# Gated recurrent mixing, normalisation and a two-expert-per-token feed-forward layer

A Trainium2 kernel in Tile, and a series of changes to it. Each change is traced through the code, then its result is given.

Sixteen blocks of 512 tokens pass through the twelve-stage generator `attention`, and the main loop interleaves the stages of up to four neighbouring blocks. Pool scatters each token's row twice, by expert, into DRAM; slots of 256 or 128 rows are then loaded on SP, run through the expert on PE, ACT and DVE, and scattered into `ys`, from which the combining functions add two rows per token, normalise and store. `manual_schedule` keeps PE, DVE, ACT and SP in code order, Tile adds the semaphores and slot waits, and `add_manual_dep` orders the DRAM rows. The sizes agree with the constants: `8 * n_blocks + 7` counts E - 1 = 7 partly filled slots, so E = 8; a `[P, 2, D]` tile fills one 2 KiB PSUM bank at D = 256; and `per` of four in `slot_first` makes NF a multiple of 4, here F = 512.

## The inputs

The reference program's inputs, by name, type and shape:

~~~text
L0_attn_x: float32 [2, 4096, 256]
L0_attn_sin: float32 [1024, 16]
L0_attn_cos: float32 [1024, 16]
L0_attn_decay: float32 [16, 2, 1]
L0_attn_Wq: float32 [256, 256]
L0_attn_Wv: float32 [256, 256]
L0_attn_Wo: float32 [256, 256]
L0_attn_Wg: float32 [256, 256]
L0_attn_ln_g: float32 [256]
L0_attn_ln_b: float32 [256]
L0_ffn_gate_W: float32 [256, 8]
L0_ffn_W1: float32 [8, 256, 512]
L0_ffn_b1: float32 [8, 512]
L0_ffn_W2: float32 [8, 512, 256]
L0_ffn_b2: float32 [8, 256]
~~~

## The kernel

This version passes the check below.

~~~python
from contextlib import ExitStack
import concourse.bass as bass
import concourse.tile as tile
from concourse import mybir
from concourse.bass import ds, ts
from concourse.masks import make_identity
from concourse._compat import with_exitstack
FP = mybir.dt.float32
I32 = mybir.dt.int32
AF = mybir.ActivationFunctionType
ALU = mybir.AluOpType
AX = mybir.AxisListType
P = 128
TB = 512
NT = TB // P
SL = 256
EPS = 1e-5
FEW = 5
LAG = 1
ENG = mybir.EngineType
IN_ORDER = {ENG.PE, ENG.DVE, ENG.Activation, ENG.SP}
SYNC = mybir.DependencyInfo(mybir.DependencyClass.Sync, mybir.DependencyReason.DATA)
GROUPS = (13, 3)
@with_exitstack
def kernel_body(
    ctx: ExitStack,
    tc: tile.TileContext,
    x: bass.AP,
    decay: bass.AP,
    wqT: bass.AP,
    wvT: bass.AP,
    wgT: bass.AP,
    woT: bass.AP,
    ln_g: bass.AP,
    ln_b: bass.AP,
    gate_w: bass.AP,
    w1: bass.AP,
    b1: bass.AP,
    w2: bass.AP,
    b2: bass.AP,
    out: bass.AP,
):
    nc = tc.nc
    B, L, D = x.shape
    H = decay.shape[0]
    E, _, F = w1.shape
    NC = D // P
    NF = F // P
    NB = B * L // TB
    BPS = L // TB
    DH = D // H
    assert sum(GROUPS) == NB
    xb = x.rearrange("b (n t p) d -> (b n) p t d", t=NT, p=P)
    ob = out.rearrange("b (n t p) d -> (b n) p t d", t=NT, p=P)
    const = ctx.enter_context(tc.tile_pool(name="const", bufs=1))
    ctx.enter_context(tc.manual_schedule(engines=IN_ORDER))
    work = ctx.enter_context(tc.tile_pool(name="work", bufs=2))
    small = ctx.enter_context(tc.tile_pool(name="small", bufs=2))
    slot = ctx.enter_context(tc.tile_pool(name="slot", bufs=2))
    ROW = D + 8
    KEPT = NC * F + D + NF + 1
    dram = ctx.enter_context(tc.tile_pool(name="dram", bufs=1, space=bass.MemoryType.DRAM))
    ps_a = ctx.enter_context(tc.tile_pool(name="ps_a", bufs=3, space=bass.MemoryType.PSUM))
    ps_y = ctx.enter_context(tc.tile_pool(name="ps_y", bufs=2, space=bass.MemoryType.PSUM))
    ps_s = ctx.enter_context(tc.tile_pool(name="ps_s", bufs=3, space=bass.MemoryType.PSUM))
    lam_col = const.tile([P, NC], FP, tag="lam_col", name="lam_col")
    x_tiles = {}
    def load_x(i):
        t = work.tile([P, NT, D], FP, tag="x", name=f"x_{i}", bufs=3)
        nc.sync.dma_start(out=t, in_=xb[i])
        x_tiles[i] = t
    def load_square(name, w):
        t = const.tile([P, NC, D], FP, tag=name, name=name)
        nc.scalar.dma_start(out=t, in_=w.rearrange("(c p) o -> p c o", p=P))
        return t
    load_x(0)
    lam_row = const.tile([1, H], FP, tag="lam_row", name="lam_row")
    nc.scalar.dma_start(out=lam_row, in_=decay[:, 1, :].rearrange("h x -> x h"))
    wv_sb = load_square("wv_sb", wvT)
    wg_sb = load_square("wg_sb", wgT)
    wq_sb = load_square("wq_sb", wqT)
    lng_sb = const.tile([P, NC], FP, tag="lng", name="lng_sb")
    nc.scalar.dma_start(out=lng_sb, in_=ln_g)
    lnb_sb = const.tile([P, NC], FP, tag="lnb", name="lnb_sb")
    nc.scalar.dma_start(out=lnb_sb, in_=ln_b)
    wo_sb = load_square("wo_sb", woT)
    gw_sb = const.tile([P, NC, E], FP, tag="gw", name="gw_sb")
    nc.scalar.dma_start(out=gw_sb, in_=gate_w.rearrange("(c p) e -> p c e", p=P))
    ident = const.tile([P, P], FP, tag="ident", name="ident")
    make_identity(nc, ident)
    ones = const.tile([P, P], FP, tag="ones", name="ones")
    nc.vector.memset(ones, 1.0)
    tri = const.tile([P, P], FP, tag="tri", name="tri")
    nc.gpsimd.affine_select(
        out=tri, in_=ones, compare_op=ALU.is_gt, fill=0.0, base=0,
        pattern=[[1, P]], channel_multiplier=-1,
    )
    half_neg = const.tile([P, NT, 1], FP, tag="half_neg", name="half_neg")
    nc.vector.memset(half_neg, -0.5)
    rank_sb = const.tile([P, NT, E], FP, tag="rank", name="rank_sb")
    for e in range(E):
        nc.vector.memset(rank_sb[:, :, e : e + 1], float(E - e))
    load_x(1)
    load_x(2)
    kept = const.tile([P, E, KEPT], FP, tag="kept", name="kept")
    w2_sb = const.tile([P, E, NF, D], FP, tag="w2_sb", name="w2_sb")
    for e in range(E):
        nc.vector.memset(kept[:, e, KEPT - 1 :], float(E - e))
    def keep(e, after):
        dma = nc.sync.dma_start(
            out=w2_sb[:, e, :, :], in_=w2[e].rearrange("(c p) d -> p c d", p=P)
        )
        if after is not None:
            tc.add_manual_dep(dma.ins, after, SYNC, reason="not all at once")
        at = 0
        for src, n in (
            (w1[e].rearrange("(c p) f -> p c f", p=P), NC),
            (b2[e : e + 1].partition_broadcast(P), 1),
            (b1[:, ts(e, NF)].unsqueeze(1), 1),
        ):
            size = n * src.shape[-1]
            nc.sync.dma_start(
                out=kept[:, e, at : at + size].rearrange("p (c f) -> p c f", c=n), in_=src
            )
            at += size
    nc.vector.tensor_scalar_mul(lng_sb, lng_sb, 0.5)
    nc.vector.tensor_scalar_mul(lnb_sb, lnb_sb, 0.5)
    MAXS = 21
    m_tab = const.tile([1, MAXS, E], FP, tag="m_tab", name="m_tab")
    nc.gpsimd.iota(m_tab, [[1, MAXS], [0, E]], base=0, channel_multiplier=0,
                   allow_small_or_imprecise_dtypes=True)
    e_tab = const.tile([1, MAXS, E], FP, tag="e_tab", name="e_tab")
    nc.gpsimd.iota(e_tab, [[0, MAXS], [1, E]], base=0, channel_multiplier=0,
                   allow_small_or_imprecise_dtypes=True)
    m_rows = const.tile([1, 4, E], FP, tag="m_rows", name="m_rows")
    nc.vector.tensor_scalar_mul(m_rows, m_tab[:, :4, :], float(SL))
    NONE = 2 * TB * max(GROUPS)
    zeros = const.tile([P, 1, D], FP, tag="zeros", name="zeros")
    nc.gpsimd.memset(zeros, 0.0)
    none = const.tile([P, 2 * E - 1, ROW - D], FP, tag="none", name="none")
    nc.gpsimd.iota(none, [[P, 2 * E - 1], [0, ROW - D]], base=NONE, channel_multiplier=1,
                   allow_small_or_imprecise_dtypes=True)
    nc.gpsimd.memset(none[:, :, 1:2], 0.0)
    def put_none(rows, k, n):
        rows = rows.rearrange("(n p) d -> p n d", p=P)
        return (
            nc.gpsimd.dma_start(out=rows[:, :, :D], in_=zeros.broadcast_to([P, n, D])),
            nc.gpsimd.dma_start(out=rows[:, :, D:], in_=none[:, k : k + n, :]),
        )
    no_rows = dram.tile([E * P, ROW], FP, tag="no_rows", name="no_rows")
    put_none(no_rows, 0, E)
    number = const.tile([P, NT, ROW - D], FP, tag="number", name="number")
    nc.gpsimd.iota(number, [[2 * P, NT], [0, ROW - D]], base=0, channel_multiplier=2,
                   allow_small_or_imprecise_dtypes=True)
    class Group:
        def __init__(self, k, n_blocks):
            self.k, self.n_blocks = k, n_blocks
            self.full = max(0, 4 * n_blocks - 7)
            self.rest = 8 * n_blocks + 7 - 2 * self.full
            assert self.rest <= MAXS
            self.cap = n_blocks * TB + P
            self.dump = E * self.cap
            rows = self.dump + (E - 1) * P
            self.xs = dram.tile([rows, ROW], FP, tag=f"xs_{k}", name=f"xs_{k}")
            self.ys = dram.tile(
                [NONE + (2 * E - 1) * P, D], FP, tag=f"ys_{k}", name=f"ys_{k}"
            )
            self.first = const.tile([P, E], FP, tag=f"first_{k}", name=f"first_{k}")
            nc.gpsimd.iota(self.first, [[self.cap, E]], base=0, channel_multiplier=0,
                           allow_small_or_imprecise_dtypes=True)
            self.base = self.first
            self.taken = const.tile([1, E], FP, tag=f"taken_{k}", name=f"taken_{k}")
            nc.vector.memset(self.taken, 0.0)
            self.filled = []
            self.stored = []
            self.dumps = const.tile([1, MAXS, 1], FP, tag=f"dumps_{k}", name=f"dumps_{k}")
            nc.vector.tensor_scalar(
                self.dumps, m_tab[:, :, 0:1], float(E - 1 - self.rest), 0.0, ALU.add, ALU.max
            )
            nc.vector.tensor_scalar(
                self.dumps, self.dumps, float(P), float(self.dump), ALU.mult, ALU.add
            )
            self.off = const.tile([1, MAXS, E], FP, tag=f"off_{k}", name=f"off_{k}")
            nc.vector.scalar_tensor_tensor(
                self.off, m_tab, float(P), self.dumps.broadcast_to([1, MAXS, E]),
                ALU.mult, ALU.subtract,
            )
        def put(self, dma):
            key = f"xs_{self.k}"
            tc.declare_no_dep(dma.ins, group=key, reason="rows of their own")
            tc.add_to_no_dep_group(key, dma.ins)
            self.filled.append(dma.ins.name)
        def put_none(self, row, e):
            self.put(nc.gpsimd.dma_start(out=self.xs[ds(row, P), :], in_=no_rows[ts(e, P), :]))
        def get(self, dma, writers):
            tc.add_to_no_dep_group(f"xs_{self.k}", dma.ins)
            for name in writers:
                tc.add_manual_dep(dma.ins, name, SYNC, reason="rows written before")
        def store(self, dma):
            key = f"ys_{self.k}"
            tc.declare_no_dep(dma.ins, group=key, reason="rows of their own")
            tc.add_to_no_dep_group(key, dma.ins)
            self.stored.append(dma.ins.name)
    groups = [Group(k, n) for k, n in enumerate(GROUPS)]
    for gr in groups:
        for dma in put_none(gr.xs[gr.dump :, :], E, E - 1):
            gr.put(dma)
    place = {}
    for gr in groups:
        for j in range(gr.n_blocks):
            place[len(place)] = (gr, j)
    def rstd_of(var, name):
        n = var.shape[1]
        r = small.tile([P, n, 1], FP, tag="rstd", name=f"rstd_{name}", bufs=4)
        nc.vector.tensor_scalar_add(r, var, EPS)
        nc.gpsimd.tensor_tensor(r, r, half_neg[:, :n, :], ALU.pow)
        return r
    def row_stats(src, name):
        mv = small.tile([P, NT, 2], FP, tag="mv", name=f"mv_{name}")
        for t in range(NT):
            st = small.tile([P, 6], FP, tag="bnst", name=f"bnst_{name}_{t}", bufs=4)
            nc.vector.bn_stats(st, src(t))
            nc.vector.bn_aggr(mv[:, t, :], st)
        return mv
    def normalise(dst, src, mv, r, name):
        less = small.tile([P, 2, 1], FP, tag="less2", name=f"less_{name}")
        nc.vector.scalar_tensor_tensor(
            less, mv[:, 2:, 0:1], -1.0, r[:, 2:, :], ALU.mult, ALU.mult
        )
        for t in range(2):
            nc.vector.tensor_scalar(
                dst[:, t, :], src(t), mv[:, t, 0:1], r[:, t, :], ALU.subtract, ALU.mult
            )
        for t in range(2, NT):
            nc.scalar.activation(
                dst[:, t, :], src(t), AF.Identity, bias=less[:, t - 2, :], scale=r[:, t, :]
            )
    def columns_of(src, dst, name):
        for c in range(NC):
            pt = ps_a.tile([P, TB], FP, tag="pa", name=f"pt_{name}_{c}")
            for t in range(NT):
                nc.tensor.transpose(pt[:, ts(t, P)], src[:, t, ts(c, P)], ident)
            nc.scalar.copy(dst[:, c, :], pt)
    def project(w, xT, o, name):
        ps = ps_a.tile([P, TB], FP, tag="pa", name=name)
        for c in range(NC):
            last = nc.tensor.matmul(
                ps, w[:, c, ts(o, P)], xT[:, c, :], start=(c == 0), stop=(c == NC - 1)
            )
        projected[0] = last.ins.name
        return ps
    projected = [None]
    states = {}
    x1s = {}
    slots = []
    def attention(i):
        x_t = x_tiles.pop(i)
        xT = work.tile([P, NC, TB], FP, tag="xT", name=f"xT_{i}")
        columns_of(x_t, xT, f"x_{i}")
        yield
        state = work.tile([P, NC, TB], FP, tag="state", name=f"state_{i}")
        for o in range(NC):
            v_ps = project(wv_sb, xT, o, f"v_{i}_{o}")
            first = i % BPS == 0
            nc.vector.tensor_tensor_scan(
                state[:, o, :],
                lam_col[:, o : o + 1].broadcast_to([P, TB]),
                v_ps,
                0.0 if first else states[i - 1][:, o, TB - 1 : TB],
                ALU.mult,
                ALU.add,
            )
        states[i] = state
        yield
        gate = work.tile([P, NC, TB], FP, tag="gate", name=f"gate_{i}")
        for o in range(NC):
            g_ps = project(wg_sb, xT, o, f"g_{i}_{o}")
            nc.scalar.activation(gate[:, o, :], g_ps, AF.Tanh, scale=0.5)
            nc.vector.scalar_tensor_tensor(
                gate[:, o, :], gate[:, o, :], 1.0, g_ps, ALU.add, ALU.mult
            )
        yield
        y = work.tile([P, NC, TB], FP, tag="y", name=f"y_{i}", bufs=1)
        for o in range(NC):
            q_ps = project(wq_sb, xT, o, f"q_{i}_{o}")
            nc.vector.tensor_tensor(y[:, o, :], q_ps, state[:, o, :], ALU.mult)
        yield
        yn = work.tile([P, NT, D], FP, tag="y", name=f"yn_{i}", bufs=1)
        yt = []
        for t2 in range(NT // 2):
            pt = ps_y.tile([P, 2, D], FP, tag="py", name=f"yt_{i}_{t2}")
            for u in range(2):
                for c in range(NC):
                    nc.tensor.transpose(
                        pt[:, u, ts(c, P)], y[:, c, ts(2 * t2 + u, P)], ident
                    )
            yt.append(pt)
        mv = row_stats(lambda t: yt[t // 2][:, t % 2, :], f"y{i}")
        r = rstd_of(mv[:, :, 1:2], f"y{i}")
        yield
        normalise(yn, lambda t: yt[t // 2][:, t % 2, :], mv, r, f"y{i}")
        yield
        yg = work.tile([P, NC, TB], FP, tag="yg", name=f"yg_{i}", bufs=1)
        for c in range(NC):
            pt = ps_a.tile([P, TB], FP, tag="pa", name=f"yc_{i}_{c}")
            for t in range(NT):
                nc.tensor.transpose(pt[:, ts(t, P)], yn[:, t, ts(c, P)], ident)
            nc.scalar.activation(
                yg[:, c, :], pt, AF.Identity,
                bias=lnb_sb[:, c : c + 1], scale=lng_sb[:, c : c + 1],
            )
            nc.vector.tensor_tensor(yg[:, c, :], yg[:, c, :], gate[:, c, :], ALU.mult)
        yield
        rr = work.tile([P, NT, ROW], FP, tag="x1", name=f"x1_{i}", bufs=3)
        nc.vector.tensor_scalar_add(rr[:, :, D:], number, float(2 * TB * place[i][1]))
        for t2 in range(NT // 2):
            o_ps = ps_a.tile([P, 2, D], FP, tag="pa", name=f"ao_{i}_{t2}")
            for u in range(2):
                for c in range(NC):
                    nc.tensor.matmul(
                        o_ps[:, u, :], yg[:, c, ts(2 * t2 + u, P)], wo_sb[:, c, :],
                        start=(c == 0), stop=(c == NC - 1),
                    )
            nc.vector.tensor_tensor(
                rr[:, 2 * t2 : 2 * t2 + 2, :D], o_ps, x_t[:, 2 * t2 : 2 * t2 + 2, :], ALU.add
            )
        x1 = rr
        mv = row_stats(lambda t: rr[:, t, :D], f"a{i}")
        r = rstd_of(mv[:, :, 1:2], f"a{i}")
        yield
        normalise(x1[:, :, :D], lambda t: rr[:, t, :D], mv, r, f"a{i}")
        x1s[i] = x1
        yield
        x1T = work.tile([P, NC, TB], FP, tag="x1T", name=f"x1T_{i}", bufs=1)
        columns_of(x1, x1T, f"x1_{i}")
        yield
        lg_ps = ps_a.tile([P, NT, E], FP, tag="pa", name=f"lg_{i}")
        for t in range(NT):
            for c in range(NC):
                nc.tensor.matmul(
                    lg_ps[:, t, :], x1T[:, c, ts(t, P)], gw_sb[:, c, :],
                    start=(c == 0), stop=(c == NC - 1),
                )
        def stat(name):
            return small.tile([P, NT, 1], FP, tag=name, name=f"{name}_{i}")
        def row(name):
            return small.tile([P, NT, E], FP, tag=name, name=f"{name}_{i}")
        def wide(s):
            return s.broadcast_to([P, NT, E])
        m = stat("m")
        nc.vector.tensor_reduce(m, lg_ps, AX.X, ALU.max)
        g = row("g")
        nc.vector.tensor_tensor(g, lg_ps, wide(m), ALU.subtract)
        nc.scalar.activation(g, g, AF.Exp)
        den = stat("den")
        nc.vector.tensor_reduce(den, g, AX.X, ALU.add)
        nc.vector.reciprocal(den, den)
        nc.vector.tensor_tensor(g, g, wide(den), ALU.mult)
        def largest(src, name, hot):
            top = stat(f"top{name}")
            nc.vector.tensor_reduce(top, src, AX.X, ALU.max)
            eq = row(f"eq{name}")
            nc.vector.tensor_tensor(eq, src, wide(top), ALU.is_equal)
            nc.vector.tensor_tensor(eq, eq, rank_sb, ALU.mult)
            best = stat(f"best{name}")
            nc.vector.tensor_reduce(best, eq, AX.X, ALU.max)
            nc.vector.tensor_tensor(hot, eq, wide(best), ALU.is_equal)
            return top, best
        hot = small.tile([P, 2, NT, E], FP, tag="hot", name=f"hot_{i}")
        top1, first = largest(g, "1", hot[:, 0])
        nc.vector.tensor_copy(x1[:, :, D + 1 : D + 2], first)
        rest = row("rest")
        nc.vector.scalar_tensor_tensor(rest, hot[:, 0], -2.0, g, ALU.mult, ALU.add)
        top2, _ = largest(rest, "2", hot[:, 1])
        tot = stat("tot")
        nc.vector.tensor_tensor(tot, top1, top2, ALU.add)
        nc.vector.tensor_scalar_add(tot, tot, 1e-8)
        nc.vector.reciprocal(tot, tot)
        second = x1[:, :, D + 3 : D + 4]
        nc.vector.tensor_tensor(second, top2, tot, ALU.mult)
        nc.vector.tensor_tensor(top1, top1, tot, ALU.mult)
        nc.vector.tensor_tensor(x1[:, :, D + 2 : D + 3], top1, second, ALU.subtract)
        gr, j = place[i]
        taken = row("took")
        nc.vector.tensor_tensor(taken, hot[:, 0], hot[:, 1], ALU.add)
        upto = small.tile([P, NT + 1, E], FP, tag="upto", name=f"upto_{i}")
        nc.vector.memset(upto[:, 0, :], 0.0)
        for t in range(NT):
            nc.vector.tensor_tensor(upto[:, t + 1, :], upto[:, t, :], taken[:, t, :], ALU.add)
        yield
        n_ps = ps_a.tile([P, NT + 1, E], FP, tag="pa", name=f"n_{i}")
        nc.tensor.matmul(n_ps, ones, upto, start=True, stop=False)
        nc.tensor.matmul(n_ps[:, :NT, :], tri, taken, start=False, stop=True)
        at = row("at")
        nc.vector.tensor_tensor(
            at, n_ps[:, :NT, :], gr.base.unsqueeze(1).broadcast_to([P, NT, E]), ALU.add
        )
        base = small.tile([P, E], FP, tag=f"base", name=f"base_{i}")
        nc.vector.tensor_tensor(base, n_ps[:, NT, :], gr.base, ALU.add)
        gr.base = base
        nc.vector.tensor_tensor(
            hot, hot, at.unsqueeze(1).broadcast_to([P, 2, NT, E]), ALU.mult
        )
        pos = small.tile([P, 2, NT, 1], I32, tag="pos", name=f"pos_{i}", bufs=3)
        with nc.allow_low_precision(reason="row numbers are whole and below 2 ** 24"):
            for k in range(2):
                nc.vector.tensor_reduce(pos[:, k], hot[:, k], AX.X, ALU.add)
        for t in range(NT):
            for k in range(2):
                gr.put(nc.gpsimd.indirect_dma_start(
                    out=gr.xs,
                    out_offset=bass.IndirectOffsetOnAxis(ap=pos[:, k, t, :], axis=0),
                    in_=x1s[i][:, t, :],
                    in_offset=None,
                ))
        schedule(gr, j)
        yield
    def schedule(gr, j):
        n = max(0, 4 * (j + 1) - 7) - max(0, 4 * j - 7)
        plan_slots(gr, f"{gr.k}_{j}", n, False)
        if j == gr.n_blocks - 1:
            ends = small.tile([1, E], I32, tag="s_ends", name=f"ends_{gr.k}")
            nc.vector.tensor_copy(ends, gr.base[:1, :])
            for e in range(E):
                row = nc.values_load(
                    ends[:, e : e + 1], engines=[ENG.Pool],
                    min_val=e * gr.cap, max_val=(e + 1) * gr.cap - P,
                )
                gr.put_none(row, e)
            plan_slots(gr, f"{gr.k}_rest", gr.rest, True)
    def plan_slots(gr, name, n, rest):
        if n == 0:
            return
        size = P if rest else SL
        def vec(tag, dtype=FP):
            return small.tile([1, E], dtype, tag=f"s_{tag}", name=f"{tag}_{name}")
        def tab(tag):
            return small.tile([1, MAXS, E], FP, tag=f"s_{tag}", name=f"{tag}_{name}")[:, :n, :]
        def wide(v):
            return v.unsqueeze(1).broadcast_to([1, n, E])
        rows = vec("rows", I32)
        nc.vector.scalar_tensor_tensor(
            rows, gr.base[:1, :], float(size - 1 if rest else 0), gr.first[:1, :],
            ALU.add, ALU.subtract,
        )
        full = vec("full", I32)
        nc.vector.tensor_single_scalar(
            full, rows, size.bit_length() - 1, ALU.logical_shift_right
        )
        if rest:
            nc.vector.tensor_scalar_mul(gr.taken, gr.taken, float(SL // P))
        free = vec("free")
        nc.vector.tensor_tensor(free, full, gr.taken, ALU.subtract)
        upto = vec("upto")
        nc.vector.tensor_tensor_scan(upto, ones[:1, :E], free, 0.0, ALU.mult, ALU.add)
        below = vec("below")
        nc.vector.tensor_tensor(below, upto, free, ALU.subtract)
        got = tab("got")
        nc.vector.tensor_tensor(got, wide(below), m_tab[:, :n, :], ALU.is_le)
        past = tab("past")
        nc.vector.tensor_tensor(past, wide(upto), m_tab[:, :n, :], ALU.is_le)
        nc.vector.tensor_tensor(got, got, past, ALU.subtract)
        row = vec("row")
        nc.vector.tensor_tensor(row, gr.taken, below, ALU.subtract)
        nc.vector.scalar_tensor_tensor(
            row, row, float(size), gr.first[:1, :], ALU.mult, ALU.add
        )
        if not rest:
            took = vec("take")
            nc.vector.tensor_reduce(took, got.rearrange("x m e -> x e m"), AX.X, ALU.add)
            nc.vector.tensor_tensor(gr.taken, gr.taken, took, ALU.add)
        off = gr.off if rest else m_rows
        nc.vector.tensor_tensor(past, wide(row), off[:, :n, :], ALU.add)
        nc.vector.tensor_tensor(past, past, got, ALU.mult)
        at = small.tile([1, MAXS, 1], FP, tag="s_at", name=f"at_{name}")[:, :n, :]
        nc.vector.tensor_reduce(at, past, AX.X, ALU.add)
        plan = small.tile([1, 2, MAXS, 1], I32, tag="s_plan", name=f"plan_{name}", bufs=5)
        if rest:
            nc.vector.tensor_tensor(plan[:, 0, :n, :], at, gr.dumps[:, :n, :], ALU.add)
        else:
            nc.vector.tensor_copy(plan[:, 0, :n, :], at)
        nc.vector.tensor_tensor(got, got, e_tab[:, :n, :], ALU.mult)
        with nc.allow_low_precision(reason="expert numbers"):
            nc.vector.tensor_reduce(plan[:, 1, :n, :], got, AX.X, ALU.add)
        for m in range(n):
            slots.append((gr, f"{name}_{m}", plan, m, size, gr.filled))
        gr.filled = []
    def load_slot(s):
        gr, name, plan, m, size, writers = s
        row = nc.values_load(
            plan[0:1, 0, m, :], engines=[ENG.SP],
            min_val=0, max_val=gr.dump + (E - 1) * P - size,
        )
        xg = slot.tile([P, SL // P, ROW], FP, tag="xg", name=f"xg_{name}", bufs=4)
        xg = xg[:, : size // P, :]
        gr.get(
            nc.sync.dma_start(
                out=xg, in_=gr.xs[ds(row, size), :].rearrange("(p t) d -> p t d", p=P),
            ),
            writers,
        )
        return gr, name, plan, m, size, xg
    def slot_columns(s):
        gr, name, plan, m, size, xg = s
        xgT = slot.tile([P, NC, SL], FP, tag="xgT", name=f"xgT_{name}")[:, :, :size]
        pt = ps_s.tile([P, NC, SL], FP, tag="ps", name=f"xt_{name}")[:, :, :size]
        for c in range(NC):
            for t in range(size // P):
                nc.tensor.transpose(pt[:, c, ts(t, P)], xg[:, t, ts(c, P)], ident)
        nc.vector.tensor_copy(xgT, pt)
        e = nc.values_load(
            plan[0:1, 1, m, :], engines=[ENG.Activation], min_val=0, max_val=E - 1
        )
        w1_t = slot.tile([P, 1, NC * F], FP, tag="w1", name=f"w1_{name}")
        nc.scalar.copy(w1_t, kept[:, ds(e, 1), : NC * F])
        wb = slot.tile([P, 1, KEPT - NC * F], FP, tag="wb", name=f"wb_{name}", bufs=3)
        nc.scalar.copy(wb, kept[:, ds(e, 1), NC * F :])
        w1_t = w1_t[:, 0, :].rearrange("p (c f) -> p c f", c=NC)
        return gr, name, plan, m, size, xg, xgT, w1_t, wb[:, 0, :]
    def slot_first(s):
        gr, name, plan, m, size, xg, xgT, w1_t, wb = s
        b1_t = wb[:, D : D + NF]
        hT = slot.tile([P, NF, SL], FP, tag="hT", name=f"hT_{name}")[:, :, :size]
        per = TB // size
        for f0 in range(0, NF, per):
            ph = ps_s.tile([P, per, size], FP, tag="ps", name=f"ph_{name}_{f0}")
            for u in range(per):
                for c in range(NC):
                    nc.tensor.matmul(
                        ph[:, u, :], w1_t[:, c, ts(f0 + u, P)], xgT[:, c, :],
                        start=(c == 0), stop=(c == NC - 1),
                    )
            for u in range(per):
                f = f0 + u
                nc.scalar.activation(
                    hT[:, f, :], ph[:, u, :], AF.Relu, bias=b1_t[:, f : f + 1]
                )
        return gr, name, plan, m, size, xg, hT, wb
    def slot_second(s):
        gr, name, plan, m, size, xg, hT, wb = s
        n_t = size // P
        b2_t = wb[:, :D].unsqueeze(1)
        e = nc.values_load(plan[0:1, 1, m, :], engines=[ENG.PE], min_val=0, max_val=E - 1)
        y = slot.tile([P, SL // P, D], FP, tag="ysl", name=f"ysl_{name}", bufs=4)[:, :n_t, :]
        po = ps_s.tile([P, SL // P, D], FP, tag="ps", name=f"po_{name}")[:, :n_t, :]
        for t in range(n_t):
            for f in range(NF):
                nc.tensor.matmul(
                    po[:, t, :], hT[:, f, ts(t, P)], w2_sb[:, ds(e, 1), f, :],
                    start=(f == 0), stop=(f == NF - 1),
                )
        first = slot.tile([P, SL // P, 1], FP, tag="first", name=f"first_{name}")[:, :n_t, :]
        nc.vector.tensor_tensor(
            first, xg[:, :, D + 1 : D + 2],
            wb[:, D + NF :].unsqueeze(1).broadcast_to([P, n_t, 1]), ALU.is_equal,
        )
        to = slot.tile([P, SL // P, 1], I32, tag="to", name=f"to_{name}", bufs=4)[:, :n_t, :]
        nc.vector.tensor_tensor(to, first, xg[:, :, D : D + 1], ALU.add)
        nc.vector.tensor_tensor(first, first, xg[:, :, D + 2 : D + 3], ALU.mult)
        nc.vector.tensor_tensor(first, first, xg[:, :, D + 3 : D + 4], ALU.add)
        nc.vector.tensor_tensor(y, po, b2_t.broadcast_to([P, n_t, D]), ALU.add)
        for t in range(n_t):
            nc.vector.scalar_tensor_tensor(
                y[:, t, :], y[:, t, :], first[:, t, :], xg[:, t, :D], ALU.mult, ALU.add
            )
        return gr, size, to, y
    def store_slot(s):
        gr, size, to, y = s
        for t in range(size // P):
            gr.store(nc.gpsimd.indirect_dma_start(
                out=gr.ys,
                out_offset=bass.IndirectOffsetOnAxis(ap=to[:, t, :], axis=0),
                in_=y[:, t, :],
                in_offset=None,
            ))
        left[gr.k] -= size // P
        if left[gr.k] == 0:
            to_load.extend((i, h) for i in place if place[i][0] is gr for h in range(HT))
    HT = NT // 2
    def load_sum(i, h):
        gr, j = place[i]
        y2 = work.tile([P, HT, 2, D], FP, tag="y2", name=f"y2_{i}_{h}", bufs=3)
        dma = nc.sync.dma_start(
            out=y2,
            in_=gr.ys[ts(2 * j + h, TB), :].rearrange("(t p k) d -> p t k d", t=HT, p=P),
        )
        for name in gr.stored:
            tc.add_manual_dep(dma.ins, name, SYNC, reason="rows stored before")
        to_weigh.extend((i, h, t, y2) for t in range(HT))
    def weigh(i, h, t, y2):
        if t == 0:
            stats[i, h] = small.tile([P, HT, 2], FP, tag="mvf", name=f"mvf_{i}_{h}")
        z = y2[:, t, 0, :]
        nc.vector.tensor_tensor(z, z, y2[:, t, 1, :], ALU.add)
        st = small.tile([P, 6], FP, tag="bnst", name=f"bnst_f{i}_{h}_{t}", bufs=4)
        nc.vector.bn_stats(st, z)
        nc.vector.bn_aggr(stats[i, h][:, t, :], st)
        if t == HT - 1:
            to_scale.append((i, h, y2))
    def scale_of(i, h, y2):
        r = rstd_of(stats[i, h][:, :, 1:2], f"f{i}_{h}")
        to_end.append((i, h, y2, r))
    def end(i, h, y2, r):
        less = small.tile([P, HT, 1], FP, tag="less", name=f"less_{i}_{h}")
        nc.vector.scalar_tensor_tensor(
            less, stats[i, h][:, :, 0:1], -1.0, r, ALU.mult, ALU.mult
        )
        for t in range(HT):
            z = y2[:, t, 0, :]
            nc.scalar.activation(z, z, AF.Identity, bias=less[:, t, :], scale=r[:, t, :])
        nc.scalar.dma_start(out=ob[i][:, ts(h, HT), :], in_=y2[:, :, 0, :])
    loaded, turned, hidden, out_of = [], [], [], []
    to_load, to_weigh, to_scale, to_end = [], [], [], []
    stats = {}
    left = {gr.k: 2 * gr.full + gr.rest for gr in groups}
    turn = [0]
    debt = [0.0]
    def load_ahead():
        while slots and len(loaded) + len(turned) < 3:
            loaded.append(load_slot(slots.pop(0)))
    def turn_ahead():
        if loaded and not turned:
            turned.append(slot_columns(loaded.pop(0)))
    def combining():
        return to_load or to_weigh or to_scale or to_end
    def some_combining(n):
        for _ in range(n):
            if to_end:
                end(*to_end.pop(0))
            if to_scale:
                scale_of(*to_scale.pop(0))
            if to_load and len(to_weigh) <= HT:
                load_sum(*to_load.pop(0))
            elif to_weigh:
                weigh(*to_weigh.pop(0))
    def half():
        turn[0] ^= 1
        done, size = 0, P
        if turn[0] or not hidden:
            load_ahead()
            turn_ahead()
            if turned:
                size = done = turned[0][4]
                hidden.append(slot_first(turned.pop(0)))
        if not done and (len(hidden) == 2 or (hidden and not turned and not slots)):
            size = done = hidden[0][4]
            out_of.append(slot_second(hidden.pop(0)))
        elif out_of:
            store_slot(out_of.pop(0))
        load_ahead()
        turn_ahead()
        todo = 3 * len(to_load) + len(to_weigh)
        debt[0] += todo * size / (P * max(1, 2 * sum(left.values()) - 8))
        some_combining(int(debt[0]))
        debt[0] -= int(debt[0])
        return done
    steps = {i: attention(i) for i in range(NB)}
    next(steps[0])
    lam_ch = const.tile([1, H, DH], FP, tag="lam_ch", name="lam_ch")
    nc.vector.tensor_copy(lam_ch, lam_row.unsqueeze(2).broadcast_to([1, H, DH]))
    lam_flat = lam_ch.rearrange("x h d -> x (h d)")
    lam_ps = ps_a.tile([P, TB], FP, tag="pa", name="lam_ps")
    for c in range(NC):
        nc.tensor.transpose(lam_ps[:, c : c + 1], lam_flat[:, ts(c, P)], ident[:1, :1])
    nc.vector.tensor_copy(lam_col, lam_ps[:, :NC])
    to_keep = list(range(E))
    for i in range(NB + 2):
        now = sum(s[4] for s in slots + loaded) + sum(s[4] for s in turned)
        now = 2 * min(5 * SL, now - SL * LAG * (i > FEW))
        def fill(n):
            nonlocal now
            if to_keep:
                keep(to_keep.pop(0), projected[0])
            load_ahead()
            for _ in range(n):
                done = 0
                while now > 0 and done < SL:
                    size = half() or SL
                    done += size
                    now -= size
        older, old, new, after = (
            steps[j] if 0 <= j < NB else iter(()) for j in (i - 2, i - 1, i, i + 1)
        )
        next(old, None)
        next(new, None)
        next(older, None)
        next(old, None)
        fill(1 if i > FEW else 0)
        next(new, None)
        next(old, None)
        next(older, None)
        fill(1)
        next(new, None)
        fill(1)
        next(old, None)
        if 0 < i < NB - 2:
            load_x(i + 2)
        next(after, None)
        fill(1)
        next(old, None)
        fill(1)
        next(older, None)
        fill(10)
    while half() or out_of:
        pass
    while combining():
        some_combining(1)
def kernel(**inputs):
    import numpy as _np
    import concourse.bacc as _bacc
    import concourse.tile as _tile
    from concourse import mybir as _mybir
    from concourse.bass_utils import run_bass_kernel_spmd as _run
    a = {name[3:]: _np.asarray(v) for name, v in inputs.items()}
    def columns(v):
        return v.reshape(-1, P).T
    laid = {
        "x": a["attn_x"],
        "decay": a["attn_decay"],
        "wqT": a["attn_Wq"].T,
        "wvT": a["attn_Wv"].T,
        "wgT": a["attn_Wg"].T,
        "woT": a["attn_Wo"].T,
        "ln_g": columns(a["attn_ln_g"]),
        "ln_b": columns(a["attn_ln_b"]),
        "gate_w": a["ffn_gate_W"],
        "w1": a["ffn_W1"],
        "b1": columns(a["ffn_b1"]),
        "w2": a["ffn_W2"],
        "b2": a["ffn_b2"],
    }
    nc = _bacc.Bacc("TRN2", target_bir_lowering=False, num_devices=1)
    arrays, args = {}, []
    for name, v in laid.items():
        v = _np.ascontiguousarray(v)
        arrays[f"in_{name}_dram"] = v
        args.append(nc.dram_tensor(f"in_{name}_dram", v.shape, _mybir.dt.from_np(v.dtype), kind="ExternalInput").ap())
    args.append(nc.dram_tensor("out_0_dram", laid["x"].shape, _mybir.dt.float32, kind="ExternalOutput").ap())
    with _tile.TileContext(nc) as tc:
        kernel_body(tc, *args)
    r = _run(nc, [arrays], core_ids=[0])
    return r.results[0]["out_0_dram"]
~~~

## The check

Each version is built for the chip and then run in the instruction-level simulator with its race detector on. The run must end, and the outputs must be finite and agree with the reference within bounds. A version can fail by a data race (a PSUM bank conflict among them), a semaphore race, a deadlock, NaN or inf, wrong values, a read of memory that it has not written, or a refusal by the build. The simulator fills memory that was never written with NaN and refuses most reads of bytes that still belong to an earlier tile. Tile gives a tile its slot at its first write; tiles of one tag take their slots in the order in which the code first writes them, while other ready work may be reordered; a deadlock over slots is found when the kernel is built.

## Change 1, to the kernel above

~~~diff
--- before.py
+++ after.py
@@ -211,7 +211,7 @@
             place[len(place)] = (gr, j)
     def rstd_of(var, name):
         n = var.shape[1]
-        r = small.tile([P, n, 1], FP, tag="rstd", name=f"rstd_{name}", bufs=4)
+        r = small.tile([P, n, 1], FP, tag="rstd", name=f"rstd_{name}", bufs=6)
         nc.vector.tensor_scalar_add(r, var, EPS)
         nc.gpsimd.tensor_tensor(r, r, half_neg[:, :n, :], ALU.pow)
         return r
@@ -255,7 +255,7 @@
     slots = []
     def attention(i):
         x_t = x_tiles.pop(i)
-        xT = work.tile([P, NC, TB], FP, tag="xT", name=f"xT_{i}")
+        xT = work.tile([P, NC, TB], FP, tag="xT", name=f"xT_{i}", bufs=1)
         columns_of(x_t, xT, f"x_{i}")
         yield
         state = work.tile([P, NC, TB], FP, tag="state", name=f"state_{i}")
@@ -549,19 +549,21 @@
                     po[:, t, :], hT[:, f, ts(t, P)], w2_sb[:, ds(e, 1), f, :],
                     start=(f == 0), stop=(f == NF - 1),
                 )
-        first = slot.tile([P, SL // P, 1], FP, tag="first", name=f"first_{name}")[:, :n_t, :]
-        nc.vector.tensor_tensor(
-            first, xg[:, :, D + 1 : D + 2],
-            wb[:, D + NF :].unsqueeze(1).broadcast_to([P, n_t, 1]), ALU.is_equal,
-        )
+        weight = slot.tile([P, SL // P, 1], FP, tag="weight", name=f"weight_{name}")[:, :n_t, :]
         to = slot.tile([P, SL // P, 1], I32, tag="to", name=f"to_{name}", bufs=4)[:, :n_t, :]
-        nc.vector.tensor_tensor(to, first, xg[:, :, D : D + 1], ALU.add)
-        nc.vector.tensor_tensor(first, first, xg[:, :, D + 2 : D + 3], ALU.mult)
-        nc.vector.tensor_tensor(first, first, xg[:, :, D + 3 : D + 4], ALU.add)
+        mine = wb[:, D + NF :]
+        nc.vector.scalar_tensor_tensor(
+            to, xg[:, :, D + 1 : D + 2], mine, xg[:, :, D : D + 1], ALU.is_equal, ALU.add
+        )
+        nc.vector.scalar_tensor_tensor(
+            weight, xg[:, :, D + 1 : D + 2], mine, xg[:, :, D + 2 : D + 3],
+            ALU.is_equal, ALU.mult,
+        )
+        nc.vector.tensor_tensor(weight, weight, xg[:, :, D + 3 : D + 4], ALU.add)
         nc.vector.tensor_tensor(y, po, b2_t.broadcast_to([P, n_t, D]), ALU.add)
         for t in range(n_t):
             nc.vector.scalar_tensor_tensor(
-                y[:, t, :], y[:, t, :], first[:, t, :], xg[:, t, :D], ALU.mult, ALU.add
+                y[:, t, :], y[:, t, :], weight[:, t, :], xg[:, t, :D], ALU.mult, ALU.add
             )
         return gr, size, to, y
     def store_slot(s):
@@ -577,9 +579,12 @@
         if left[gr.k] == 0:
             to_load.extend((i, h) for i in place if place[i][0] is gr for h in range(HT))
     HT = NT // 2
+    HELD = 4
+    held = [0]
     def load_sum(i, h):
         gr, j = place[i]
-        y2 = work.tile([P, HT, 2, D], FP, tag="y2", name=f"y2_{i}_{h}", bufs=3)
+        y2 = work.tile([P, HT, 2, D], FP, tag="y2", name=f"y2_{i}_{h}", bufs=HELD)
+        held[0] += 1
         dma = nc.sync.dma_start(
             out=y2,
             in_=gr.ys[ts(2 * j + h, TB), :].rearrange("(t p k) d -> p t k d", t=HT, p=P),
@@ -589,7 +594,7 @@
         to_weigh.extend((i, h, t, y2) for t in range(HT))
     def weigh(i, h, t, y2):
         if t == 0:
-            stats[i, h] = small.tile([P, HT, 2], FP, tag="mvf", name=f"mvf_{i}_{h}")
+            stats[i, h] = small.tile([P, HT, 2], FP, tag="mvf", name=f"mvf_{i}_{h}", bufs=HELD + 1)
         z = y2[:, t, 0, :]
         nc.vector.tensor_tensor(z, z, y2[:, t, 1, :], ALU.add)
         st = small.tile([P, 6], FP, tag="bnst", name=f"bnst_f{i}_{h}_{t}", bufs=4)
@@ -609,6 +614,7 @@
             z = y2[:, t, 0, :]
             nc.scalar.activation(z, z, AF.Identity, bias=less[:, t, :], scale=r[:, t, :])
         nc.scalar.dma_start(out=ob[i][:, ts(h, HT), :], in_=y2[:, :, 0, :])
+        held[0] -= 1
     loaded, turned, hidden, out_of = [], [], [], []
     to_load, to_weigh, to_scale, to_end = [], [], [], []
     stats = {}
@@ -624,15 +630,15 @@
     def combining():
         return to_load or to_weigh or to_scale or to_end
     def some_combining(n):
+        while to_end:
+            end(*to_end.pop(0))
         for _ in range(n):
-            if to_end:
-                end(*to_end.pop(0))
-            if to_scale:
-                scale_of(*to_scale.pop(0))
-            if to_load and len(to_weigh) <= HT:
+            if to_load and len(to_weigh) <= HT and held[0] < HELD:
                 load_sum(*to_load.pop(0))
             elif to_weigh:
                 weigh(*to_weigh.pop(0))
+        while to_scale:
+            scale_of(*to_scale.pop(0))
     def half():
         turn[0] ^= 1
         done, size = 0, P
~~~

The diff makes `xT` single-buffered, fuses the `first` comparison in `slot_second` into two `scalar_tensor_tensor` calls, gates `load_sum` on `held`, drains `to_end` and `to_scale` outside the loop, and resizes `y2`, `mvf` and `rstd`. Two things are to be checked: whether every `project` reading `xT` is issued before the next block's `columns_of` writes it, and whether each `y2` slot's `end` is issued before its reuse.

`xT` is written by `nc.scalar.copy(dst[:, c, :], pt)` in the first stage of `attention` and read only by the `project` matmuls of stages two to four. In iteration i the three `next(new, None)` calls issue those stages for block i. `next(after, None)`, which issues `columns_of` for block i+1, stands behind the third of them. The ACT copy into the single slot therefore waits only for transposes and matmuls already issued on PE, and none of these needs that copy.

`load_sum` raises `held[0]`, `end` lowers it, and a load needs `held[0] < HELD`. With four `y2` tiles open, a pass can only `weigh` or do nothing. `while to_scale` then issues every waiting `scale_of`, and `while to_end` opens the next call, so a fifth load always stands behind an `end`. Four `mvf` tiles live in five slots. Four waiting `rstd` tiles and the one that `attention` carries across a `fill` take five of six. The fourth `y2` buffer uses the 4 KiB that `xT` gives up, and every wait points at earlier code.

Verdict: it passes the check.

Result: the version passed the check.

## Change 2, on top of change 1

~~~diff
--- before.py
+++ after.py
@@ -255,7 +255,7 @@
     slots = []
     def attention(i):
         x_t = x_tiles.pop(i)
-        xT = work.tile([P, NC, TB], FP, tag="xT", name=f"xT_{i}", bufs=1)
+        xT = work.tile([P, NC, TB], FP, tag="xT", name=f"xT_{i}")
         columns_of(x_t, xT, f"x_{i}")
         yield
         state = work.tile([P, NC, TB], FP, tag="state", name=f"state_{i}")
~~~

The diff removes `bufs=1` from `xT`, so that tag takes the `work` pool's two buffers again while `y2` keeps its `HELD` buffers. Two things are to be checked: whether the per-partition SBUF total of all pools stays within what the build allows, and whether the `project` calls that read an `xT` tile are all issued before `columns_of` writes its slot again.

Without `bufs=1`, `xT` takes two buffers of NC x TB x 4 = 2 x 512 x 4 bytes, so 8 KiB instead of 4, while `y2` keeps four tiles of 4 KiB. `work` adds up to 12 for `x`, 24 for `xT`, `state` and `gate`, 12 for `y`, `yg` and `x1T`, 12.4 for `x1` and 16 for `y2`, together 76.4 KiB. With D = 256, F = 512 and E = 8, `const` is about 87.6, mostly `kept` at 40.2 and `w2_sb` at 32, and `small` is 7.8. These three pools hold 171.8 KiB when `slot` is placed. `slot` needs about 39.5, which makes 211.4 against the 208 KiB that the Trainium skill's page on SBUF calls usable. The version it starts from needs 207.4, so less than 1 KiB was free.

The readers of `xT` are the `project` calls behind the three `next(new, None)`, all issued before `next(after, None)` starts the next `columns_of`. With two slots the reused tile is older still. That order is sound, but the pool `slot` does not fit.

Verdict: the build refuses it.

Result: the version was refused by the build.

~~~text
ValueError: Not enough space for pool "slot" with 39.53125 kb per partition, max_allocated=0 in MemoryType.SB. There was 35.96875 kb per partition left
  Pool allocated at kernel.py:59
  line 746, in kernel: kernel_body(tc, *args)
~~~

## Change 3, on top of change 1

~~~diff
--- before.py
+++ after.py
@@ -630,10 +630,12 @@
     def combining():
         return to_load or to_weigh or to_scale or to_end
     def some_combining(n):
-        while to_end:
-            end(*to_end.pop(0))
         for _ in range(n):
-            if to_load and len(to_weigh) <= HT and held[0] < HELD:
+            if to_end:
+                end(*to_end.pop(0))
+            if to_scale:
+                scale_of(*to_scale.pop(0))
+            if to_load and len(to_weigh) <= HT:
                 load_sum(*to_load.pop(0))
             elif to_weigh:
                 weigh(*to_weigh.pop(0))
~~~

The diff moves `end` back inside the loop of `some_combining` and adds `scale_of` there, one of each per pass, keeps the closing `while to_scale`, and removes the `held` test before `load_sum`. Two things are to be checked: whether each `y2` and `mvf` slot's `end` is issued before its next writer, and whether a `rstd` tile left waiting in `to_end` between calls is read before later `rstd_of` calls need its slot.

Each pass issues at most one `end`, one `scale_of`, and then one load or `weigh`. A tile needs HT = 2 `weigh` passes, so tiles enter `to_scale` at most every second pass, and the closing `while to_scale` or the next pass takes each one out. At a load, `len(to_weigh) <= HT` leaves at most one unweighed tile, `to_scale` is empty, and `to_end` holds at most the tile scaled in this pass. The new `y2` tile is at most the third in four slots. At a first `weigh`, at most the tile scaled in this pass still needs its `mvf`, so at most two of five are live. `held` is counted but nothing needs to read it.

`attention` carries an `rstd` tile from its fifth to its sixth stage with no `fill` between, and from its eighth to its ninth across one `fill(1)`: one tile at a time. `to_end` keeps at most one more between calls, even while `int(debt[0])` stays zero. At most two of six slots are then taken, so a new `rstd_of` finds a free one, and in a pass `end` reads the old tile first. `while combining()` issues whatever remains.

Verdict: it passes the check.

Result: the version passed the check.
